# A change to a kernel

A Trainium2 kernel in Tile. Each change is traced through the code before it is run; then its result is given, and at the end why.

## The inputs

From the reference program:

~~~python
kernel_name = 'mk_hybrid_d2_jaxref_r8_9e3780'
~~~

The reference program's inputs, by name, type and shape:

~~~text
L0_attn_a_x: float32 [4, 256, 256]
L0_attn_a_Wk: float32 [256, 256]
L0_attn_a_bk: float32 [256]
L0_attn_a_Wv: float32 [256, 256]
L0_attn_a_bv: float32 [256]
L0_attn_a_Wr: float32 [256, 256]
L0_attn_a_br: float32 [256]
L0_attn_a_Wo: float32 [256, 256]
L0_attn_a_bo: float32 [256]
L0_attn_a_tmk: float32 [256]
L0_attn_a_tmv: float32 [256]
L0_attn_a_tmr: float32 [256]
L0_attn_a_u: float32 [256]
L0_attn_a_w: float32 [256]
L0_attn_b_in_proj_w: float32 [1160, 256]
L0_attn_b_conv_w: float32 [640, 4]
L0_attn_b_conv_b: float32 [640]
L0_attn_b_dt_bias: float32 [8]
L0_attn_b_A_log: float32 [8]
L0_attn_b_D: float32 [8]
L0_attn_b_norm_w: float32 [512]
L0_attn_b_out_proj_w: float32 [256, 512]
L0_ffn_wg: float32 [256, 8]
L0_ffn_W: float32 [8, 256, 256]
L0_ffn_b: float32 [8, 256]
L1_attn_a_Wq: float32 [256, 256]
L1_attn_a_Wk: float32 [256, 64]
L1_attn_a_Wv: float32 [256, 64]
L1_attn_a_Wo: float32 [256, 256]
L1_attn_a_bo: float32 [256]
L1_attn_b_Wq: float32 [256, 256]
L1_attn_b_Wkv: float32 [256, 128]
L1_attn_b_Wo: float32 [256, 256]
L1_attn_b_bo: float32 [256]
L1_ffn_router_w: float32 [32, 256]
L1_ffn_gate_w: float32 [32, 96, 256]
L1_ffn_up_w: float32 [32, 96, 256]
L1_ffn_down_w: float32 [32, 256, 96]
~~~

## The kernel

This version passes the check below.

~~~python
from contextlib import ExitStack
import concourse.bass as bass
import concourse.tile as tile
from concourse import mybir
from concourse.masks import make_identity
from concourse._compat import with_exitstack
F32 = mybir.dt.float32
I32 = mybir.dt.int32
U32 = mybir.dt.uint32
AF = mybir.ActivationFunctionType
ALU = mybir.AluOpType
AX = mybir.AxisListType
PSUM = bass.MemoryType.PSUM
P = 128
D = 256
NC = D // P
NG = 2
TG = 512
S = 256
NT = TG // P
E0 = 8
E1 = 32
I1 = 96
TOPK = 4
NH, HP, NS = 8, 64, 64
DI = NH * HP
AH, AG, AD = 16, 4, 16
NEG = -1e30
@with_exitstack
def two_blocks(ctx: ExitStack, tc: tile.TileContext, a: dict, out: bass.AP):
    nc = tc.nc
    const = ctx.enter_context(tc.tile_pool(name="const", bufs=1))
    small = ctx.enter_context(tc.tile_pool(name="small", bufs=3))
    com = ctx.enter_context(tc.tile_pool(name="com", bufs=2))
    ps = ctx.enter_context(tc.tile_pool(name="ps", bufs=5, space=PSUM))
    psa = ctx.enter_context(tc.tile_pool(name="psa", bufs=3, space=PSUM))
    def mm_tile(name, parts=P):
        return ps.tile([P, 512], F32, tag="mm", name=name)[:parts]
    def acc_tile(name):
        return psa.tile([P, 512], F32, tag="acc", name=name)
    def load(name, shape, pool, eng=None):
        t = pool.tile(shape, F32, tag=name, name=f"{name}_sb")
        (eng or nc.sync).dma_start(t, a[name])
        return t
    x = []
    xin = a["x"].rearrange("(g t p) d -> g p t d", g=NG, p=P)
    xout = out.rearrange("(g t p) d -> g p t d", g=NG, p=P)
    for g in range(NG):
        xg = const.tile([P, NT, D], F32, tag=f"x{g}", name=f"x{g}")
        for t in range(NT):
            nc.sync.dma_start(xg[:, t, :], xin[g, :, t, :])
        x.append(xg)
    ident = const.tile([P, P], F32, tag="ident", name="ident")
    make_identity(nc, ident)
    neghalf = const.tile([P, NT], F32, tag="neghalf", name="neghalf")
    nc.gpsimd.memset(neghalf, -0.5)
    vec = load("vec", [P, NC, 8], const, nc.scalar)
    row = const.tile([P, 3 * D + 3 * NH], F32, tag="row", name="row")
    nc.scalar.dma_start(row, a["row"].partition_broadcast(P))
    bo0, bo1a, bo1b = (row[:, i * D:(i + 1) * D] for i in range(3))
    dtb, alog, dres = (row[:, 3 * D + i * NH:3 * D + (i + 1) * NH] for i in range(3))
    def rsqrt(dst, src, n):
        nc.gpsimd.tensor_tensor(dst, src, neghalf[:, :n], ALU.pow)
    def layernorm_T(g, name, dst):
        xg = x[g]
        st = small.tile([P, NT, 6], F32, tag="bnst", name=f"st_{name}")
        mv = small.tile([P, NT, 2], F32, tag="bnmv", name=f"mv_{name}")
        for t in range(NT):
            nc.vector.bn_stats(st[:, t, :], xg[:, t, :])
            nc.vector.bn_aggr(mv[:, t, :], st[:, t, :])
        var = small.tile([P, NT], F32, tag="var", name=f"var_{name}")
        nc.vector.tensor_scalar(var, mv[:, :, 1], 1e-5, None, ALU.add)
        rstd = small.tile([P, NT], F32, tag="rstd", name=f"rstd_{name}")
        rsqrt(rstd, var, NT)
        xn = com.tile([P, NT, D], F32, tag="xn", name=f"xn_{name}")
        for t in range(NT):
            nc.vector.tensor_scalar(
                xn[:, t, :], xg[:, t, :], mv[:, t, 0:1], rstd[:, t:t + 1],
                ALU.subtract, ALU.mult)
        for c in range(NC):
            pt = mm_tile(f"pt_{name}_{c}")
            for t in range(NT):
                nc.tensor.transpose(
                    pt[:, t * P:(t + 1) * P], xn[:, t, c * P:(c + 1) * P], ident)
            d = dst(c)
            nc.scalar.copy(d, pt.rearrange("p (b s) -> p b s", b=2) if len(d.shape) == 3 else pt)
    def normed(g, name):
        xnT = com.tile([P, NC, TG], F32, tag="xnT", name=f"xnT_{name}")
        layernorm_T(g, name, lambda c: xnT[:, c, :])
        return xnT
    def project(dst, w, rhs, n=NC):
        for c in range(n):
            nc.tensor.matmul(dst, w(c), rhs(c), start=(c == 0), stop=(c == n - 1))
    def add_row(g, r):
        nc.gpsimd.tensor_tensor(
            x[g], x[g], r.unsqueeze(1).to_broadcast([P, NT, D]), ALU.add)
    def project_out(g, t, name, lhs, w, n):
        po = mm_tile(f"po_{name}_{t}")
        project(po[:, :D], lhs, w, n)
        nc.vector.tensor_tensor(x[g][:, t, :], po[:, :D], x[g][:, t, :], ALU.add)
    def l0_attn_a(pool, wpool):
        wk, wv, wr, wo = (
            load(n, [P, NC, D], wpool, nc.scalar if i % 2 else nc.sync)
            for i, n in enumerate(("L0a_Wk", "L0a_Wv", "L0a_Wr", "L0a_Wo")))
        tm = vec[:, :, 0:3]
        bk, bv, br, u, w = (vec[:, :, i] for i in range(3, 8))
        omt = const.tile([P, NC, 3], F32, tag="omt", name="omt")
        nc.vector.tensor_scalar(omt, tm, -1.0, 1.0, ALU.mult, ALU.add)
        bku = const.tile([P, NC], F32, tag="bku", name="bku")
        nc.vector.tensor_tensor(bku, bk, u, ALU.add)
        bkuw = const.tile([P, NC], F32, tag="bkuw", name="bkuw")
        nc.vector.tensor_tensor(bkuw, bku, w, ALU.subtract)
        negw = const.tile([P, NC], F32, tag="negw", name="negw")
        nc.vector.tensor_scalar(negw, w, -1.0, None, ALU.mult)
        mixed = []
        for g in range(NG):
            xp = pool.tile([P, NC, 2, S + 1], F32, tag="xp", name=f"xp_{g}")
            nc.gpsimd.memset(xp[:, :, :, 0:1], 0.0)
            layernorm_T(g, f"a0_{g}", lambda c: xp[:, c, :, 1:S + 1])
            add_row(g, bo0)
            mix = []
            for j in range(3):
                m = pool.tile([P, NC, 2, S], F32, tag=f"mix{j}", name=f"mix{j}_{g}")
                for c in range(NC):
                    tmp = pool.tile([P, 2, S], F32, tag="mixtmp", name=f"mixtmp_{g}_{j}_{c}")
                    nc.scalar.activation(
                        tmp, xp[:, c, :, 0:S], AF.Copy, scale=omt[:, c, j:j + 1])
                    nc.vector.scalar_tensor_tensor(
                        m[:, c], xp[:, c, :, 1:S + 1], tm[:, c, j:j + 1], tmp,
                        ALU.mult, ALU.add)
                m = m.rearrange("p c b s -> p c (b s)")
                if j == 2:
                    nc.scalar.activation(m, m, AF.Silu)
                mix.append(m)
            mixed.append(mix)
        for g in range(NG):
            mk, mv_, mr = mixed[g]
            yT = pool.tile([P, NC, TG], F32, tag="yT", name=f"yT_{g}")
            for e in range(NC):
                es = slice(e * P, (e + 1) * P)
                def new(n):
                    return pool.tile([P, 2, S], F32, tag=n, name=f"{n}_{g}_{e}")
                def flat(t):
                    return t.rearrange("p b s -> p (b s)")
                pk = mm_tile(f"pk_{g}_{e}")
                project(pk, lambda c: wk[:, c, es], lambda c: mk[:, c, :])
                top, low = new("top"), new("low")
                nc.vector.tensor_scalar(
                    flat(top), pk, bku[:, e:e + 1], w[:, e:e + 1], ALU.add, ALU.max)
                nc.vector.tensor_scalar(
                    flat(low), pk, bkuw[:, e:e + 1], 0.0, ALU.add, ALU.min)
                nc.scalar.activation(top, top, AF.Exp, bias=negw[:, e:e + 1], scale=-1.0)
                nc.scalar.activation(low, low, AF.Exp)
                pv = mm_tile(f"pv_{g}_{e}")
                project(pv, lambda c: wv[:, c, es], lambda c: mv_[:, c, :])
                ev = new("ev")
                nc.vector.scalar_tensor_tensor(
                    flat(ev), pv, bv[:, e:e + 1], flat(low), ALU.add, ALU.mult)
                sa, sb = new("sa"), new("sb")
                for b in range(2):
                    nc.vector.tensor_tensor_scan(
                        sa[:, b, :], top[:, b, :], ev[:, b, :], 0.0, ALU.mult, ALU.add)
                    nc.vector.tensor_tensor_scan(
                        sb[:, b, :], top[:, b, :], low[:, b, :], 0.0, ALU.mult, ALU.add)
                rb = new("rb")
                nc.vector.reciprocal(flat(rb), flat(sb))
                nc.gpsimd.tensor_tensor(sa, sa, rb, ALU.mult)
                pr = mm_tile(f"pr_{g}_{e}")
                project(pr, lambda c: wr[:, c, es], lambda c: mr[:, c, :])
                nc.vector.scalar_tensor_tensor(
                    yT[:, e, :], pr, br[:, e:e + 1], flat(sa), ALU.add, ALU.mult)
            for t in range(NT):
                project_out(g, t, f"a0_{g}", lambda c: yT[:, c, t * P:(t + 1) * P],
                            lambda c: wo[:, c, :], NC)
    def l0_ffn(name, wg, W, b, desc):
        for g in range(NG):
            xnT = normed(g, f"{name}_{g}")
            pl = mm_tile(f"pl_{name}_{g}")[:, :NT * E0].rearrange("p (t e) -> p t e", e=E0)
            for t in range(NT):
                project(pl[:, t, :], lambda c: xnT[:, c, t * P:(t + 1) * P],
                        lambda c: wg[:, c, :])
            def new(n, w=E0):
                return small.tile([P, NT, w], F32, tag=f"f0{n}", name=f"{n}_{name}_{g}")
            mx = new("mx", 1)
            nc.vector.tensor_reduce(mx, pl, AX.X, ALU.max)
            ls = new("ls")
            nc.vector.tensor_tensor(ls, pl, mx.to_broadcast([P, NT, E0]), ALU.subtract)
            ex = new("ex")
            nc.scalar.activation(ex, ls, AF.Exp)
            sm = new("sm", 1)
            nc.vector.tensor_reduce(sm, ex, AX.X, ALU.add)
            pm = new("pm", 1)
            nc.vector.tensor_reduce(pm, ex, AX.X, ALU.max)
            nc.vector.reciprocal(sm, sm)
            nc.vector.tensor_tensor(pm, pm, sm, ALU.mult)
            key = new("key")
            nc.vector.scalar_tensor_tensor(
                key, ls, 0.0, desc.unsqueeze(1).to_broadcast([P, NT, E0]),
                ALU.is_ge, ALU.mult)
            km = new("km", 1)
            nc.vector.tensor_reduce(km, key, AX.X, ALU.max)
            comb = new("comb")
            nc.vector.tensor_tensor(comb, key, km.to_broadcast([P, NT, E0]), ALU.is_equal)
            nc.vector.tensor_tensor(comb, comb, pm.to_broadcast([P, NT, E0]), ALU.mult)
            pc = mm_tile(f"pc_{name}_{g}", E0)
            for t in range(NT):
                nc.tensor.transpose(pc[:, t * P:(t + 1) * P], comb[:, t, :], ident)
            cT = small.tile([E0, TG], F32, tag="f0cT", name=f"cT_{name}_{g}")
            nc.scalar.copy(cT, pc)
            for t in range(NT):
                for pr in range(E0 // 2):
                    pe = mm_tile(f"pe_{name}_{g}_{t}_{pr}")
                    project(pe, lambda c: xnT[:, c, t * P:(t + 1) * P],
                            lambda c: W[:, c, pr * 512:(pr + 1) * 512])
                    for h in range(2):
                        e = 2 * pr + h
                        nc.vector.scalar_tensor_tensor(
                            x[g][:, t, :], pe[:, h * D:(h + 1) * D], comb[:, t, e:e + 1],
                            x[g][:, t, :], ALU.mult, ALU.add)
                project_out(g, t, f"{name}_{g}", lambda c: cT[:, t * P:(t + 1) * P],
                            lambda c: b, 1)
    def l0_attn_b(pool, win, wout, cw, nw, m384, strict, ones):
        negA = const.tile([P, NH], F32, tag="negA", name="negA")
        nc.scalar.activation(negA, alog, AF.Exp)
        nc.vector.tensor_scalar(negA, negA, -1.0, None, ALU.mult)
        tiles = [(DI + j * P, P) for j in range(4)] + [(2 * DI, NS), (2 * DI + NS, NS)]
        keep = []
        for g in range(NG):
            xnT = normed(g, f"b0_{g}")
            hT = []
            for j, (col, m) in enumerate(tiles):
                pcv = mm_tile(f"pcv_{g}_{j}", m)
                project(pcv, lambda c: win[:, c, col:col + m], lambda c: xnT[:, c, :])
                pcv = pcv.rearrange("p (b s) -> p b s", b=2)
                cv = pool.tile([P, 2, S], F32, tag=f"cv{j}", name=f"cv{j}_{g}")[:m]
                nc.scalar.activation(
                    cv, pcv, AF.Identity, scale=cw[:m, j, 3:4], bias=cw[:m, j, 4:5])
                for k in range(3):
                    sh = 3 - k
                    nc.vector.scalar_tensor_tensor(
                        cv[:, :, sh:], pcv[:, :, :S - sh], cw[:m, j, k:k + 1],
                        cv[:, :, sh:], ALU.mult, ALU.add)
                nc.scalar.activation(cv, cv, AF.Silu)
                hT.append(cv.rearrange("p b s -> p (b s)"))
            pd = mm_tile(f"pd_{g}")[:, :NT * NH].rearrange("p (t h) -> p t h", h=NH)
            sg = pool.tile([P, NT, DI], F32, tag="sg", name=f"sg_{g}")
            for t in range(NT):
                project(pd[:, t, :], lambda c: xnT[:, c, t * P:(t + 1) * P],
                        lambda c: win[:, c, 2 * DI + 2 * NS:])
            v = small.tile([P, NT, NH], F32, tag="dtv", name=f"dtv_{g}")
            nc.vector.tensor_tensor(
                v, pd, dtb.unsqueeze(1).to_broadcast([P, NT, NH]), ALU.add)
            for t in range(NT):
                pg = mm_tile(f"pg_{g}_{t}")
                project(pg, lambda c: xnT[:, c, t * P:(t + 1) * P], lambda c: win[:, c, :DI])
                nc.scalar.activation(sg[:, t, :], pg, AF.Silu)
            keep.append((hT, v, sg))
        steps = []
        for g in range(NG):
            v = keep[g][1]
            def new(n):
                return small.tile([P, NT, NH], F32, tag=f"dt{n}", name=f"dt{n}_{g}")
            z, w1, ln, eq, dt, ad = (new(n) for n in ("z", "w1", "ln", "eq", "dt", "ad"))
            nc.scalar.activation(z, v, AF.Abs)
            nc.scalar.activation(z, z, AF.Exp, scale=-1.0)
            nc.vector.tensor_scalar(w1, z, 1.0, None, ALU.add)
            nc.scalar.activation(ln, w1, AF.Ln)
            nc.vector.tensor_scalar(eq, w1, 1.0, None, ALU.is_equal)
            nc.vector.tensor_tensor(ln, ln, eq, ALU.add)
            nc.vector.scalar_tensor_tensor(w1, w1, -1.0, eq, ALU.add, ALU.add)
            nc.vector.reciprocal(w1, w1)
            nc.vector.tensor_tensor(ln, ln, w1, ALU.mult)
            nc.vector.tensor_tensor(ln, ln, z, ALU.mult)
            nc.vector.scalar_tensor_tensor(dt, v, 0.0, ln, ALU.max, ALU.add)
            nc.vector.tensor_tensor(
                ad, dt, negA.unsqueeze(1).to_broadcast([P, NT, NH]), ALU.mult)
            steps.append((dt, ad))
        for g in range(NG):
            hT, _, sg = keep[g]
            dt, ad = steps[g]
            hdt = pool.tile([P, NT, NH, HP], F32, tag="hdt", name=f"hdt_{g}")
            hd = pool.tile([P, NT, NH, HP], F32, tag="hd", name=f"hd_{g}")
            for t in range(NT):
                ph = mm_tile(f"ph_{g}_{t}")
                for j in range(4):
                    nc.tensor.transpose(
                        ph[:, j * P:(j + 1) * P], hT[j][:, t * P:(t + 1) * P], ident)
                ph = ph.rearrange("p (h q) -> p h q", h=NH)
                nc.vector.tensor_tensor(
                    hdt[:, t], ph, dt[:, t, :].unsqueeze(2).to_broadcast([P, NH, HP]), ALU.mult)
                nc.vector.tensor_tensor(
                    hd[:, t], ph, dres.unsqueeze(2).to_broadcast([P, NH, HP]), ALU.mult)
            for b in range(2):
                s0, s1 = b * S, b * S + P
                BT, CT = hT[4], hT[5]
                pG = mm_tile(f"pG_{g}_{b}")
                nc.tensor.matmul(pG[:, :S], BT[:, s0:s0 + P], CT[:, s0:s0 + S],
                                 start=True, stop=True)
                nc.tensor.matmul(pG[:, S:S + P], BT[:, s1:s1 + P], CT[:, s1:s1 + P],
                                 start=True, stop=True)
                Gm = pool.tile([P, S + P], F32, tag="Gm", name=f"Gm_{g}_{b}")
                nc.vector.tensor_tensor(Gm, pG[:, :S + P], m384, ALU.mult)
                pY = [acc_tile(f"pY{i}_{g}_{b}") for i in range(2)]
                def apply(h, L):
                    hs = slice(h * HP, (h + 1) * HP)
                    nc.tensor.matmul(pY[0][:, hs], L[:, :P], hdt[:, 2 * b, h, :],
                                     start=True, stop=True)
                    nc.tensor.matmul(pY[1][:, hs], L[:, P:S], hdt[:, 2 * b, h, :],
                                     start=True, stop=False)
                    nc.tensor.matmul(pY[1][:, hs], L[:, S:], hdt[:, 2 * b + 1, h, :],
                                     start=False, stop=True)
                behind = []
                for h in range(NH):
                    n = f"{g}_{b}_{h}"
                    au = pool.tile([P, S + P], F32, tag="au", name=f"au_{n}", bufs=4)
                    nc.gpsimd.tensor_scalar(
                        au[:, :S], m384[:, :S], ad[:, 2 * b, h:h + 1], None, ALU.mult)
                    nc.gpsimd.tensor_scalar(
                        au[:, S:], m384[:, S:], ad[:, 2 * b + 1, h:h + 1], None, ALU.mult)
                    pS = mm_tile(f"pS_{n}")
                    nc.tensor.matmul(pS[:, :S], strict, au[:, :S], start=True, stop=False)
                    nc.tensor.matmul(pS[:, P:S], ones, au[:, S:], start=False, stop=True)
                    nc.tensor.matmul(pS[:, S:S + P], strict, au[:, S:], start=True, stop=True)
                    L = pool.tile([P, S + P], F32, tag="L", name=f"L_{n}", bufs=4)
                    nc.scalar.activation(L, pS[:, :S + P], AF.Exp)
                    nc.vector.tensor_tensor(L, L, Gm, ALU.mult)
                    behind.append((h, L))
                    if len(behind) > 2:
                        apply(*behind.pop(0))
                for h, L in behind:
                    apply(h, L)
                ss = small.tile([P, 2], F32, tag="ss", name=f"ss_{g}_{b}")
                yf = pool.tile([P, 2, DI], F32, tag="yf", name=f"yf_{g}_{b}")
                for i in range(2):
                    t = 2 * b + i
                    nc.vector.tensor_tensor(
                        yf[:, i, :], pY[i], hd[:, t].rearrange("p h q -> p (h q)"), ALU.add)
                    nc.gpsimd.tensor_tensor(yf[:, i, :], yf[:, i, :], sg[:, t, :], ALU.mult)
                    sq = pool.tile([P, DI], F32, tag="sq", name=f"sq_{g}_{b}_{i}")
                    nc.scalar.activation(
                        sq, yf[:, i, :], AF.Square, accum_out=ss[:, i:i + 1])
                rs = small.tile([P, 2], F32, tag="rs", name=f"rs_{g}_{b}")
                nc.vector.tensor_scalar(ss, ss, 1.0 / DI, 1e-6, ALU.mult, ALU.add)
                rsqrt(rs, ss, 2)
                yfT = pool.tile([P, 4, S], F32, tag="yfT", name=f"yfT_{g}_{b}")
                for cc in range(2):
                    pt = mm_tile(f"pyt_{g}_{b}_{cc}")
                    for k in range(2):
                        c = 2 * cc + k
                        for i in range(2):
                            nc.tensor.transpose(
                                pt[:, k * S + i * P:k * S + (i + 1) * P],
                                yf[:, i, c * P:(c + 1) * P], ident)
                    for k in range(2):
                        c = 2 * cc + k
                        nc.scalar.activation(
                            yfT[:, c, :], pt[:, k * S:(k + 1) * S], AF.Copy,
                            scale=nw[:, c:c + 1])
                for i in range(2):
                    t = 2 * b + i
                    po = mm_tile(f"pob_{g}_{t}")
                    project(po[:, :D], lambda c: yfT[:, c, i * P:(i + 1) * P],
                            lambda c: wout[:, c, :], 4)
                    nc.vector.scalar_tensor_tensor(
                        x[g][:, t, :], po[:, :D], rs[:, i:i + 1], x[g][:, t, :],
                        ALU.mult, ALU.add)
    def l1_attn(name, pool, wq, wk, wv, wo, bo, head, biased):
        for g in range(NG):
            xnT = normed(g, f"{name}_{g}")
            add_row(g, bo)
            qT = pool.tile([P, AG, TG], F32, tag="qT", name=f"qT_{name}_{g}")
            for c in range(AH // AG):
                pq = mm_tile(f"pq_{name}_{g}_{c}")
                project(pq, lambda k: wq[:, k, c, :], lambda k: xnT[:, k, :])
                nc.scalar.activation(qT[:, c, :], pq, AF.Copy, scale=AD ** -0.5)
            pk = mm_tile(f"pk_{name}_{g}")
            project(pk, lambda k: wk[:, k, :], lambda k: xnT[:, k, :])
            kT = pool.tile([P, TG], F32, tag="kT", name=f"kT_{name}_{g}")
            nc.vector.tensor_copy(kT, pk)
            pv = mm_tile(f"pv_{name}_{g}")
            for t in range(NT):
                project(pv[:, t * 64:(t + 1) * 64], lambda k: xnT[:, k, t * P:(t + 1) * P],
                        lambda k: wv[:, k, :])
            v = pool.tile([P, NT, AG, AD], F32, tag="v", name=f"v_{name}_{g}")
            nc.vector.tensor_copy(
                v.rearrange("p t g d -> p (t g d)"), pv[:, :NT * AG * AD])
            def begin(b, qt):
                pctx = acc_tile(f"pctx_{name}_{g}_{b}_{qt}")
                rsum = small.tile([P, AH], F32, tag="rsum", name=f"rsum_{name}_{g}_{b}_{qt}")
                return pctx, rsum
            def weigh(b, qt, s, pctx, rsum):
                nk = qt + 1
                per = 4 // nk
                q0 = b * S + qt * P
                strip = slice(32 * s, 32 * s + 32)
                pr = pool.tile([P, 4, nk * P], F32, tag=f"pr{nk}",
                               name=f"pr_{name}_{g}_{b}_{qt}_{s}", bufs=4)
                nmx = small.tile([P, 4], F32, tag="nmx",
                                 name=f"nmx_{name}_{g}_{b}_{qt}_{s}", bufs=6)
                for c0 in range(0, 4, per):
                    n = f"{name}_{g}_{b}_{qt}_{s}_{c0}"
                    pS = mm_tile(f"pS_{n}").rearrange("p (c k) -> p c k", c=per)
                    for i in range(per):
                        nc.tensor.matmul(
                            pS[:, i, :], qT[strip, c0 + i, q0:q0 + P],
                            kT[strip, b * S:b * S + nk * P], start=True, stop=True)
                    biased(qt, s, c0, pr[:, c0:c0 + per, :], pS)
                    nc.vector.tensor_reduce(
                        nmx[:, c0:c0 + per], pr[:, c0:c0 + per, :], AX.X, ALU.max,
                        negate=True)
                for c in range(4):
                    h = head(c, s)
                    nc.scalar.activation(
                        pr[:, c, :], pr[:, c, :], AF.Exp, bias=nmx[:, c:c + 1],
                        accum_out=rsum[:, h:h + 1])
                return pr
            def gather(b, qt, s, pctx, pr):
                nk = qt + 1
                prT = []
                for kt in range(nk):
                    n = f"{name}_{g}_{b}_{qt}_{s}_{kt}"
                    pT = mm_tile(f"pT_{n}")
                    for c in range(4):
                        nc.tensor.transpose(
                            pT[:, c * P:(c + 1) * P], pr[:, c, kt * P:(kt + 1) * P], ident)
                    T = pool.tile([P, 4, P], F32, tag="prT", name=f"prT_{n}", bufs=4)
                    Tf = T.rearrange("p c q -> p (c q)")
                    if (s + kt) % 2:
                        nc.scalar.copy(Tf, pT)
                    else:
                        nc.vector.tensor_copy(Tf, pT)
                    prT.append(T)
                for c in range(4):
                    h = head(c, s)
                    for kt in range(nk):
                        nc.tensor.matmul(
                            pctx[:, h * AD:(h + 1) * AD], prT[kt][:, c, :],
                            v[:, 2 * b + kt, s, :], start=(kt == 0), stop=(kt == nk - 1))
            def finish(b, qt, pctx, rsum):
                n = f"{name}_{g}_{b}_{qt}"
                nc.vector.reciprocal(rsum, rsum)
                cx = pool.tile([P, AH, AD], F32, tag="cx", name=f"cx_{n}")
                nc.vector.tensor_tensor(
                    cx, pctx[:, :D].rearrange("p (h d) -> p h d", h=AH),
                    rsum.unsqueeze(2).to_broadcast([P, AH, AD]), ALU.mult)
                cxf = cx.rearrange("p h d -> p (h d)")
                pc = mm_tile(f"pcT_{n}")
                for c in range(NC):
                    nc.tensor.transpose(
                        pc[:, c * P:(c + 1) * P], cxf[:, c * P:(c + 1) * P], ident)
                cT = pool.tile([P, NC * P], F32, tag="cT", name=f"cT_{n}")
                nc.scalar.copy(cT, pc[:, :NC * P])
                project_out(g, 2 * b + qt, f"{name}_{g}", lambda c: cT[:, c * P:(c + 1) * P],
                            lambda c: wo[:, c, :], NC)
            behind = []
            def step():
                (b, qt, s, pctx, rsum), pr = behind.pop(0)
                gather(b, qt, s, pctx, pr)
                if s == AG - 1:
                    finish(b, qt, pctx, rsum)
            for b in range(2):
                for qt in range(2):
                    pctx, rsum = begin(b, qt)
                    for s in range(AG):
                        unit = (b, qt, s, pctx, rsum)
                        behind.append((unit, weigh(*unit)))
                        if len(behind) > 2:
                            step()
            while behind:
                step()
    def l1_ffn(name, pool, rw, gw, uw, dw, iota):
        work = []
        for g in range(NG):
            xnT = normed(g, f"{name}_{g}")
            pl = mm_tile(f"pl_{name}_{g}")[:, :NT * E1].rearrange("p (t e) -> p t e", e=E1)
            for t in range(NT):
                project(pl[:, t, :], lambda c: xnT[:, c, t * P:(t + 1) * P],
                        lambda c: rw[:, c, :])
            mx = small.tile([P, NT, 1], F32, tag="f1mx", name=f"mx_{name}_{g}")
            nc.vector.tensor_reduce(mx, pl, AX.X, ALU.max)
            ex = small.tile([P, NT, E1], F32, tag="f1ex", name=f"ex_{name}_{g}")
            nc.vector.tensor_tensor(ex, pl, mx.to_broadcast([P, NT, E1]), ALU.subtract)
            nc.scalar.activation(ex, ex, AF.Exp)
            m8 = small.tile([P, NT, 8], F32, tag="f1m8", name=f"m8_{name}_{g}")
            i8 = small.tile([P, NT, 8], U32, tag="f1i8", name=f"i8_{name}_{g}")
            for t in range(NT):
                nc.vector.max(m8[:, t, :], ex[:, t, :])
                nc.vector.max_index(i8[:, t, :], m8[:, t, :], ex[:, t, :])
            f8 = small.tile([P, NT, 8], F32, tag="f1f8", name=f"f8_{name}_{g}")
            nc.vector.tensor_copy(f8, i8)
            wt = small.tile([P, NT, E1], F32, tag="f1wt", name=f"wt_{name}_{g}")
            for t in range(NT):
                nc.vector.tensor_scalar(
                    wt[:, t, :], iota, f8[:, t, 0:1], None, ALU.is_equal)
                for j in range(1, TOPK):
                    nc.vector.scalar_tensor_tensor(
                        wt[:, t, :], iota, f8[:, t, j:j + 1], wt[:, t, :],
                        ALU.is_equal, ALU.add)
            nc.vector.tensor_tensor(wt, wt, ex, ALU.mult)
            sm = small.tile([P, NT, 1], F32, tag="f1sm", name=f"sm_{name}_{g}")
            nc.vector.tensor_reduce(sm, wt, AX.X, ALU.add)
            nc.vector.reciprocal(sm, sm)
            nc.vector.tensor_tensor(wt, wt, sm.to_broadcast([P, NT, E1]), ALU.mult)
            work.append((xnT, wt))
        def inner(g, e):
            xnT = work[g][0]
            pg = mm_tile(f"pg_{name}_{g}_{e}", I1)
            project(pg, lambda c: gw[:, c, e, :], lambda c: xnT[:, c, :])
            pu = mm_tile(f"pu_{name}_{g}_{e}", I1)
            project(pu, lambda c: uw[:, c, e, :], lambda c: xnT[:, c, :])
            h = pool.tile([P, TG], F32, tag="hf", name=f"h_{name}_{g}_{e}")[:I1]
            nc.scalar.activation(h, pg, AF.Silu)
            nc.vector.tensor_tensor(h, h, pu, ALU.mult)
            return h
        def outer(g, e, h):
            wt = work[g][1]
            for tt in range(NT // 2):
                po = acc_tile(f"pd_{name}_{g}_{e}_{tt}")
                for k in range(2):
                    t = 2 * tt + k
                    nc.tensor.matmul(
                        po[:, k * D:(k + 1) * D], h[:, t * P:(t + 1) * P], dw[:, e, :],
                        start=True, stop=True)
                for k in range(2):
                    t = 2 * tt + k
                    nc.vector.scalar_tensor_tensor(
                        x[g][:, t, :], po[:, k * D:(k + 1) * D], wt[:, t, e:e + 1],
                        x[g][:, t, :], ALU.mult, ALU.add)
        ahead = None
        for g in range(NG):
            for e in range(E1):
                h = inner(g, e)
                if ahead is not None:
                    outer(*ahead)
                ahead = (g, e, h)
        outer(*ahead)
    with ExitStack() as l0:
        w0 = l0.enter_context(tc.tile_pool(name="w0", bufs=1))
        with tc.tile_pool(name="a0", bufs=2) as pool:
            l0_attn_a(pool, w0)
        wg = load("L0f_wg", [P, NC, E0], w0, nc.scalar)
        eb = load("L0f_b", [E0, D], w0, nc.scalar)
        W = w0.tile([P, NC, E0 * D], F32, tag="L0f_W", name="L0f_W_sb")
        for pr in range(4):
            nc.sync.dma_start(W[:, :, pr * 512:(pr + 1) * 512], a["L0f_W"][:, :, pr * 512:(pr + 1) * 512])
        win = load("L0b_in", [P, NC, 2 * DI + 2 * NS + NH], w0)
        wout = load("L0b_out", [P, 4, D], w0)
        cw = load("L0b_conv", [P, 6, 5], w0, nc.scalar)
        nw = load("L0b_norm", [P, 4], w0, nc.scalar)
        di = w0.tile([P, E0], I32, tag="di", name="di")
        nc.gpsimd.iota(di, pattern=[[-1, E0]], base=E0, channel_multiplier=0)
        desc = w0.tile([P, E0], F32, tag="desc", name="desc")
        nc.vector.tensor_copy(desc, di)
        ones = w0.tile([P, P], F32, tag="ones", name="ones")
        nc.gpsimd.memset(ones, 1.0)
        m384 = w0.tile([P, S + P], F32, tag="m384", name="m384")
        nc.gpsimd.memset(m384, 1.0)
        for lo in (0, S):
            nc.gpsimd.affine_select(
                m384[:, lo:lo + P], m384[:, lo:lo + P], pattern=[[1, P]],
                compare_op=ALU.is_ge, fill=0.0, base=0, channel_multiplier=-1)
        strict = w0.tile([P, P], F32, tag="strict", name="strict")
        nc.gpsimd.affine_select(
            strict, ones, pattern=[[-1, P]], compare_op=ALU.is_gt, fill=0.0,
            base=0, channel_multiplier=1)
        wa, wb = (
            [load(f"L1{l}_Wq", [P, NC, AG, P], const), load(f"L1{l}_Wk", [P, NC, P], const),
             load(f"L1{l}_Wv", [P, NC, AG * AD], const), load(f"L1{l}_Wo", [P, NC, D], const)]
            for l in "ab")
        l0_ffn("f00", wg, W, eb, desc)
        with tc.tile_pool(name="b0", bufs=2) as pool:
            l0_attn_b(pool, win, wout, cw, nw, m384, strict, ones)
        l0_ffn("f01", wg, W, eb, desc)
    w1 = ctx.enter_context(tc.tile_pool(name="w1", bufs=1))
    act = ctx.enter_context(tc.tile_pool(name="act", bufs=2))
    rw = load("L1f_router", [P, NC, E1], w1)
    gw = w1.tile([P, NC, E1, I1], F32, tag="gw", name="gw")
    uw = w1.tile([P, NC, E1, I1], F32, tag="uw", name="uw")
    dw = w1.tile([I1, E1, D], F32, tag="dw", name="dw")
    for e in range(0, E1, 8):
        es = slice(e, e + 8)
        nc.sync.dma_start(gw[:, :, es, :], a["L1f_gate"][:, :, es, :])
        nc.sync.dma_start(uw[:, :, es, :], a["L1f_up"][:, :, es, :])
        nc.sync.dma_start(dw[:, es, :], a["L1f_down"][:, es, :])
    ii = w1.tile([P, S], I32, tag="ii", name="ii")
    nc.gpsimd.iota(ii[:, :E1], pattern=[[1, E1]], base=0, channel_multiplier=0)
    iota = w1.tile([P, E1], F32, tag="iota", name="iota")
    nc.vector.tensor_copy(iota, ii[:, :E1])
    cm = []
    for qt in range(2):
        n = (qt + 1) * P
        m = w1.tile([P, n], F32, tag=f"cm{qt}", name=f"cm{qt}")
        nc.gpsimd.memset(m, 0.0)
        nc.gpsimd.affine_select(
            m, m, pattern=[[-1, n]], compare_op=ALU.is_ge, fill=NEG,
            base=qt * P, channel_multiplier=1)
        cm.append(m)
    df = []
    for qt in range(2):
        n = (qt + 1) * P
        nc.gpsimd.iota(ii[:, :n], pattern=[[1, n]], base=-qt * P, channel_multiplier=-1)
        m = w1.tile([P, n], F32, tag=f"df{qt}", name=f"df{qt}")
        nc.vector.tensor_copy(m, ii[:, :n])
        nc.gpsimd.affine_select(
            m, m, pattern=[[-1, n]], compare_op=ALU.is_ge, fill=NEG,
            base=qt * P, channel_multiplier=1)
        df.append(m)
    def causal(qt, s, c0, to, of):
        nc.vector.tensor_tensor(
            to, of, cm[qt].unsqueeze(1).to_broadcast(list(to.shape)), ALU.add)
    def alibi(qt, s, c0, to, of):
        for i in range(to.shape[1]):
            slope = float((2.0 ** -0.5) ** ((c0 + i) * AG + s + 1))
            nc.vector.scalar_tensor_tensor(
                to[:, i, :], df[qt], slope, of[:, i, :], ALU.mult, ALU.add)
    l1_attn("a1", act, *wa, bo1a, lambda c, s: s * 4 + c, causal)
    l1_ffn("f10", act, rw, gw, uw, dw, iota)
    l1_attn("b1", act, *wb, bo1b, lambda c, s: c * AG + s, alibi)
    l1_ffn("f11", act, rw, gw, uw, dw, iota)
    for g in range(NG):
        for t in range(NT):
            nc.sync.dma_start(xout[g, :, t, :], x[g][:, t, :])
def _chunks(w, k=P):
    import numpy as np
    return np.ascontiguousarray(np.moveaxis(w.reshape(w.shape[0] // k, k, *w.shape[1:]), 1, 0))
def _layout(i):
    import numpy as np
    f = {}
    f["x"] = np.ascontiguousarray(i["L0_attn_a_x"].reshape(NG * TG, D))
    f["vec"] = _chunks(np.stack(
        [i[f"L0_attn_a_{n}"] for n in ("tmk", "tmv", "tmr", "bk", "bv", "br", "u", "w")], axis=1))
    f["row"] = np.concatenate(
        [i[n] for n in ("L0_attn_a_bo", "L1_attn_a_bo", "L1_attn_b_bo", "L0_attn_b_dt_bias",
                        "L0_attn_b_A_log", "L0_attn_b_D")])
    for n in ("Wk", "Wv", "Wr", "Wo"):
        f[f"L0a_{n}"] = _chunks(i[f"L0_attn_a_{n}"].T)
    f["L0f_wg"] = _chunks(i["L0_ffn_wg"])
    f["L0f_W"] = _chunks(i["L0_ffn_W"].transpose(2, 0, 1).reshape(D, E0 * D))
    f["L0f_b"] = i["L0_ffn_b"]
    f["L0b_in"] = _chunks(i["L0_attn_b_in_proj_w"].T)
    f["L0b_out"] = _chunks(i["L0_attn_b_out_proj_w"].T)
    f["L0b_norm"] = _chunks(i["L0_attn_b_norm_w"])
    cv = np.concatenate([i["L0_attn_b_conv_w"], i["L0_attn_b_conv_b"][:, None]], axis=1)
    conv = np.zeros((P, 6, 5), np.float32)
    conv[:, :4] = _chunks(cv[:DI])
    conv[:NS, 4] = cv[DI:DI + NS]
    conv[:NS, 5] = cv[DI + NS:]
    f["L0b_conv"] = conv
    def padded(w):
        p = np.zeros((*w.shape[:-1], 32), np.float32)
        p[..., :AD] = w
        return p
    wq = i["L1_attn_a_Wq"].reshape(D, AG, 4, AD).transpose(0, 2, 1, 3)
    f["L1a_Wq"] = _chunks(padded(wq).reshape(D, 4, P))
    f["L1a_Wk"] = _chunks(padded(i["L1_attn_a_Wk"].reshape(D, AG, AD)).reshape(D, P))
    f["L1a_Wv"] = _chunks(i["L1_attn_a_Wv"])
    f["L1a_Wo"] = _chunks(i["L1_attn_a_Wo"])
    f["L1b_Wq"] = _chunks(padded(i["L1_attn_b_Wq"].reshape(D, 4, AG, AD)).reshape(D, 4, P))
    kv = i["L1_attn_b_Wkv"]
    f["L1b_Wk"] = _chunks(padded(kv[:, :AG * AD].reshape(D, AG, AD)).reshape(D, P))
    f["L1b_Wv"] = _chunks(kv[:, AG * AD:])
    f["L1b_Wo"] = _chunks(i["L1_attn_b_Wo"])
    f["L1f_router"] = _chunks(i["L1_ffn_router_w"].T)
    f["L1f_gate"] = _chunks(i["L1_ffn_gate_w"].transpose(2, 0, 1))
    f["L1f_up"] = _chunks(i["L1_ffn_up_w"].transpose(2, 0, 1))
    f["L1f_down"] = i["L1_ffn_down_w"].transpose(2, 0, 1)
    return {n: np.ascontiguousarray(v) for n, v in f.items()}
def kernel(**inputs):
    import numpy as np
    import concourse.bacc as bacc
    from concourse.bass_utils import run_bass_kernel_spmd
    laid = _layout({n: np.asarray(v) for n, v in inputs.items()})
    nc = bacc.Bacc("TRN2", target_bir_lowering=False, num_devices=1)
    arrays, args = {}, {}
    for name, v in laid.items():
        arrays[f"in_{name}"] = v
        args[name] = nc.dram_tensor(
            f"in_{name}", v.shape, mybir.dt.from_np(v.dtype), kind="ExternalInput").ap()
    out = nc.dram_tensor("out_0", (NG * TG, D), F32, kind="ExternalOutput").ap()
    with tile.TileContext(nc) as tc:
        two_blocks(tc, args, out)
    r = run_bass_kernel_spmd(nc, [arrays], core_ids=[0])
    return r.results[0]["out_0"].reshape(4, S, D)
~~~

## The check

Each version is built for the chip and then run in the instruction-level simulator with its race detector on. The run must end, and the outputs must be finite and agree with the reference within bounds. A version can fail by a data race, a semaphore race, a deadlock, NaN or inf, wrong values, a read of memory that it has not written, or a refusal by the build. The simulator fills memory that was never written with NaN and refuses most reads of bytes that still belong to an earlier tile. Tile gives a tile its slot at its first write; tiles of one tag take their slots in the order in which the code first writes them, while other ready work may be reordered; a deadlock over slots is found when the kernel is built.

## Change 1, to the kernel above

~~~diff
--- before.py
+++ after.py
@@ -32,8 +32,8 @@
     const = ctx.enter_context(tc.tile_pool(name="const", bufs=1))
     small = ctx.enter_context(tc.tile_pool(name="small", bufs=3))
     com = ctx.enter_context(tc.tile_pool(name="com", bufs=2))
-    ps = ctx.enter_context(tc.tile_pool(name="ps", bufs=5, space=PSUM))
-    psa = ctx.enter_context(tc.tile_pool(name="psa", bufs=3, space=PSUM))
+    ps = ctx.enter_context(tc.tile_pool(name="ps", bufs=6, space=PSUM))
+    psa = ctx.enter_context(tc.tile_pool(name="psa", bufs=2, space=PSUM))
     def mm_tile(name, parts=P):
         return ps.tile([P, 512], F32, tag="mm", name=name)[:parts]
     def acc_tile(name):
@@ -364,7 +364,8 @@
                     nc.vector.scalar_tensor_tensor(
                         x[g][:, t, :], po[:, :D], rs[:, i:i + 1], x[g][:, t, :],
                         ALU.mult, ALU.add)
-    def l1_attn(name, pool, wq, wk, wv, wo, bo, head, biased):
+    def l1_attn(name, pool, wq, wk, wv, wo, bo, head, fix):
+        tri, zero, kaug, slope, vaug, nmx = fix
         for g in range(NG):
             xnT = normed(g, f"{name}_{g}")
             add_row(g, bo)
@@ -372,102 +373,114 @@
             for c in range(AH // AG):
                 pq = mm_tile(f"pq_{name}_{g}_{c}")
                 project(pq, lambda k: wq[:, k, c, :], lambda k: xnT[:, k, :])
-                nc.scalar.activation(qT[:, c, :], pq, AF.Copy, scale=AD ** -0.5)
+                if slope is None:
+                    nc.scalar.activation(qT[:, c, :], pq, AF.Copy, scale=AD ** -0.5)
+                else:
+                    nc.scalar.activation(
+                        qT[:, c, :], pq, AF.Identity, scale=AD ** -0.5, bias=slope[:, c:c + 1])
             pk = mm_tile(f"pk_{name}_{g}")
             project(pk, lambda k: wk[:, k, :], lambda k: xnT[:, k, :])
             kT = pool.tile([P, TG], F32, tag="kT", name=f"kT_{name}_{g}")
-            nc.vector.tensor_copy(kT, pk)
+            nc.vector.tensor_tensor(
+                kT.rearrange("p (b s) -> p b s", b=2), pk.rearrange("p (b s) -> p b s", b=2),
+                kaug.unsqueeze(1).to_broadcast([P, 2, S]), ALU.add)
             pv = mm_tile(f"pv_{name}_{g}")
             for t in range(NT):
                 project(pv[:, t * 64:(t + 1) * 64], lambda k: xnT[:, k, t * P:(t + 1) * P],
                         lambda k: wv[:, k, :])
-            v = pool.tile([P, NT, AG, AD], F32, tag="v", name=f"v_{name}_{g}")
+            v = vaug[g]
             nc.vector.tensor_copy(
-                v.rearrange("p t g d -> p (t g d)"), pv[:, :NT * AG * AD])
-            def begin(b, qt):
-                pctx = acc_tile(f"pctx_{name}_{g}_{b}_{qt}")
-                rsum = small.tile([P, AH], F32, tag="rsum", name=f"rsum_{name}_{g}_{b}_{qt}")
-                return pctx, rsum
-            def weigh(b, qt, s, pctx, rsum):
+                v[:, :, :, :AD],
+                pv[:, :NT * AG * AD].rearrange("p (t g d) -> p t g d", t=NT, g=AG))
+            def peak(u, b, qt):
+                n = f"{name}_{g}_{b}_{qt}"
                 nk = qt + 1
+                w = nk * P
+                q0 = b * S + qt * P
+                mx = nmx[u % len(nmx)]
                 per = 4 // nk
-                q0 = b * S + qt * P
-                strip = slice(32 * s, 32 * s + 32)
-                pr = pool.tile([P, 4, nk * P], F32, tag=f"pr{nk}",
-                               name=f"pr_{name}_{g}_{b}_{qt}_{s}", bufs=4)
-                nmx = small.tile([P, 4], F32, tag="nmx",
-                                 name=f"nmx_{name}_{g}_{b}_{qt}_{s}", bufs=6)
                 for c0 in range(0, 4, per):
-                    n = f"{name}_{g}_{b}_{qt}_{s}_{c0}"
-                    pS = mm_tile(f"pS_{n}").rearrange("p (c k) -> p c k", c=per)
+                    banks = [mm_tile(f"pS_{n}_{c0}_{s}") for s in range(AG)]
                     for i in range(per):
+                        for s in range(AG):
+                            strip = slice(32 * s, 32 * s + 32)
+                            nc.tensor.matmul(
+                                banks[s][:, i * w:(i + 1) * w], qT[strip, c0 + i, q0:q0 + P],
+                                kT[strip, b * S:b * S + w], start=True, stop=True)
+                    for s in range(AG):
+                        for i in range(per):
+                            junk = pool.tile([P, S], F32, tag="junk", name=f"junk_{n}_{c0}_{s}_{i}", bufs=1)
+                            col = 32 * s + AD
+                            nc.vector.tensor_tensor_reduce(
+                                out=junk[:, :w], in0=banks[s][:, i * w:(i + 1) * w],
+                                in1=tri[:, S - w:], scale=1.0, scalar=NEG, op0=ALU.add,
+                                op1=ALU.max, accum_out=mx[:, c0 + i, col:col + 1])
+                pT = mm_tile(f"pm_{n}")
+                for c in range(4):
+                    nc.tensor.transpose(pT[:, c * P:(c + 1) * P], mx[:, c, :], ident)
+                qm = pool.tile([P, AG, P], F32, tag="qm", name=f"qm_{n}")
+                nc.vector.tensor_tensor(
+                    qm, pT.rearrange("p (c q) -> p c q", c=AG), qT[:, :, q0:q0 + P], ALU.add)
+                return qm
+            def weigh(b, qt, qm):
+                n = f"{name}_{g}_{b}_{qt}"
+                pc = acc_tile(f"pctx_{n}")
+                for kt in range(qt + 1):
+                    k0 = b * S + kt * P
+                    banks = [mm_tile(f"pST_{n}_{kt}_{s}") for s in range(AG)]
+                    for s in range(AG):
+                        strip = slice(32 * s, 32 * s + 32)
                         nc.tensor.matmul(
-                            pS[:, i, :], qT[strip, c0 + i, q0:q0 + P],
-                            kT[strip, b * S:b * S + nk * P], start=True, stop=True)
-                    biased(qt, s, c0, pr[:, c0:c0 + per, :], pS)
-                    nc.vector.tensor_reduce(
-                        nmx[:, c0:c0 + per], pr[:, c0:c0 + per, :], AX.X, ALU.max,
-                        negate=True)
-                for c in range(4):
-                    h = head(c, s)
-                    nc.scalar.activation(
-                        pr[:, c, :], pr[:, c, :], AF.Exp, bias=nmx[:, c:c + 1],
-                        accum_out=rsum[:, h:h + 1])
-                return pr
-            def gather(b, qt, s, pctx, pr):
-                nk = qt + 1
-                prT = []
-                for kt in range(nk):
-                    n = f"{name}_{g}_{b}_{qt}_{s}_{kt}"
-                    pT = mm_tile(f"pT_{n}")
-                    for c in range(4):
-                        nc.tensor.transpose(
-                            pT[:, c * P:(c + 1) * P], pr[:, c, kt * P:(kt + 1) * P], ident)
-                    T = pool.tile([P, 4, P], F32, tag="prT", name=f"prT_{n}", bufs=4)
-                    Tf = T.rearrange("p c q -> p (c q)")
-                    if (s + kt) % 2:
-                        nc.scalar.copy(Tf, pT)
-                    else:
-                        nc.vector.tensor_copy(Tf, pT)
-                    prT.append(T)
-                for c in range(4):
-                    h = head(c, s)
-                    for kt in range(nk):
+                            banks[s], kT[strip, k0:k0 + P],
+                            qm[strip].rearrange("p c q -> p (c q)"), start=True, stop=True)
+                    ps_ = []
+                    for s in range(AG):
+                        pT = pool.tile([P, AG, P], F32, tag="pT", name=f"pT_{n}_{kt}_{s}", bufs=8)
+                        nc.scalar.activation(pT.rearrange("p c q -> p (c q)"), banks[s], AF.Exp)
+                        if kt == qt:
+                            nc.gpsimd.affine_select(
+                                pT, pT, pattern=[[0, AG], [1, P]], compare_op=ALU.is_ge,
+                                fill=zero, base=0, channel_multiplier=-1)
+                        ps_.append(pT)
+                    for s in range(AG):
                         nc.tensor.matmul(
-                            pctx[:, h * AD:(h + 1) * AD], prT[kt][:, c, :],
-                            v[:, 2 * b + kt, s, :], start=(kt == 0), stop=(kt == nk - 1))
-            def finish(b, qt, pctx, rsum):
+                            pc[32 * s:32 * s + 32, :], v[:, 2 * b + kt, s, :],
+                            ps_[s].rearrange("p c q -> p (c q)"),
+                            start=(kt == 0), stop=(kt == qt))
+                return pc
+            def finish(b, qt, pc):
                 n = f"{name}_{g}_{b}_{qt}"
-                nc.vector.reciprocal(rsum, rsum)
+                cu = pool.tile([P, AG, P], F32, tag="cu", name=f"cu_{n}")
+                nc.scalar.copy(cu.rearrange("p c q -> p (c q)"), pc)
+                pu = mm_tile(f"pu_{n}")
+                for c in range(AG):
+                    nc.tensor.transpose(pu[:, c * P:(c + 1) * P], cu[:, c, :], ident)
+                pu = pu.rearrange("p (c s e) -> p c s e", c=AG, s=AG)
+                rs = small.tile([P, AG, AG, 1], F32, tag="rs4", name=f"rs4_{n}")
+                nc.vector.reciprocal(rs, pu[:, :, :, AD:AD + 1])
                 cx = pool.tile([P, AH, AD], F32, tag="cx", name=f"cx_{n}")
+                order = "p (s c) d -> p c s d" if head(0, 1) == 4 else "p (c s) d -> p c s d"
                 nc.vector.tensor_tensor(
-                    cx, pctx[:, :D].rearrange("p (h d) -> p h d", h=AH),
-                    rsum.unsqueeze(2).to_broadcast([P, AH, AD]), ALU.mult)
+                    cx.rearrange(order, s=AG), pu[:, :, :, :AD],
+                    rs.to_broadcast([P, AG, AG, AD]), ALU.mult)
                 cxf = cx.rearrange("p h d -> p (h d)")
-                pc = mm_tile(f"pcT_{n}")
+                pcT = mm_tile(f"pcT_{n}")
                 for c in range(NC):
                     nc.tensor.transpose(
-                        pc[:, c * P:(c + 1) * P], cxf[:, c * P:(c + 1) * P], ident)
+                        pcT[:, c * P:(c + 1) * P], cxf[:, c * P:(c + 1) * P], ident)
                 cT = pool.tile([P, NC * P], F32, tag="cT", name=f"cT_{n}")
-                nc.scalar.copy(cT, pc[:, :NC * P])
+                nc.scalar.copy(cT, pcT[:, :NC * P])
                 project_out(g, 2 * b + qt, f"{name}_{g}", lambda c: cT[:, c * P:(c + 1) * P],
                             lambda c: wo[:, c, :], NC)
-            behind = []
-            def step():
-                (b, qt, s, pctx, rsum), pr = behind.pop(0)
-                gather(b, qt, s, pctx, pr)
-                if s == AG - 1:
-                    finish(b, qt, pctx, rsum)
-            for b in range(2):
-                for qt in range(2):
-                    pctx, rsum = begin(b, qt)
-                    for s in range(AG):
-                        unit = (b, qt, s, pctx, rsum)
-                        behind.append((unit, weigh(*unit)))
-                        if len(behind) > 2:
-                            step()
-            while behind:
-                step()
+            units = [(b, qt) for b in range(2) for qt in range(2)]
+            qms, pcs = {}, {}
+            for i in range(len(units) + 2):
+                if i < len(units):
+                    qms[i] = peak(i, *units[i])
+                if 0 <= i - 1 < len(units):
+                    pcs[i - 1] = weigh(*units[i - 1], qms.pop(i - 1))
+                if i >= 2:
+                    finish(*units[i - 2], pcs.pop(i - 2))
     def l1_ffn(name, pool, rw, gw, uw, dw, iota):
         work = []
         for g in range(NG):
@@ -586,36 +599,44 @@
     nc.gpsimd.iota(ii[:, :E1], pattern=[[1, E1]], base=0, channel_multiplier=0)
     iota = w1.tile([P, E1], F32, tag="iota", name="iota")
     nc.vector.tensor_copy(iota, ii[:, :E1])
-    cm = []
-    for qt in range(2):
-        n = (qt + 1) * P
-        m = w1.tile([P, n], F32, tag=f"cm{qt}", name=f"cm{qt}")
-        nc.gpsimd.memset(m, 0.0)
-        nc.gpsimd.affine_select(
-            m, m, pattern=[[-1, n]], compare_op=ALU.is_ge, fill=NEG,
-            base=qt * P, channel_multiplier=1)
-        cm.append(m)
-    df = []
-    for qt in range(2):
-        n = (qt + 1) * P
-        nc.gpsimd.iota(ii[:, :n], pattern=[[1, n]], base=-qt * P, channel_multiplier=-1)
-        m = w1.tile([P, n], F32, tag=f"df{qt}", name=f"df{qt}")
-        nc.vector.tensor_copy(m, ii[:, :n])
-        nc.gpsimd.affine_select(
-            m, m, pattern=[[-1, n]], compare_op=ALU.is_ge, fill=NEG,
-            base=qt * P, channel_multiplier=1)
-        df.append(m)
-    def causal(qt, s, c0, to, of):
-        nc.vector.tensor_tensor(
-            to, of, cm[qt].unsqueeze(1).to_broadcast(list(to.shape)), ALU.add)
-    def alibi(qt, s, c0, to, of):
-        for i in range(to.shape[1]):
-            slope = float((2.0 ** -0.5) ** ((c0 + i) * AG + s + 1))
-            nc.vector.scalar_tensor_tensor(
-                to[:, i, :], df[qt], slope, of[:, i, :], ALU.mult, ALU.add)
-    l1_attn("a1", act, *wa, bo1a, lambda c, s: s * 4 + c, causal)
+    tri = w1.tile([P, S], F32, tag="tri", name="tri")
+    nc.gpsimd.memset(tri, 0.0)
+    nc.gpsimd.affine_select(
+        tri, tri, pattern=[[-1, S]], compare_op=ALU.is_ge, fill=NEG, base=P,
+        channel_multiplier=1)
+    zero = nc.gpsimd.to_reg(0.0)
+    e16 = w1.tile([P, 1], F32, tag="e16", name="e16")
+    e17 = w1.tile([P, 1], F32, tag="e17", name="e17")
+    for e, r in ((e16, AD), (e17, AD + 1)):
+        nc.vector.tensor_reduce(
+            e, ident.rearrange("p (s r) -> p s r", s=AG)[:, :, r], AX.X, ALU.add)
+    nc.gpsimd.iota(ii, pattern=[[1, S]], base=0, channel_multiplier=0)
+    kaug = w1.tile([P, S], F32, tag="kaug", name="kaug")
+    nc.vector.tensor_copy(kaug, ii)
+    nc.vector.tensor_scalar(kaug, kaug, e17, e16, ALU.mult, ALU.subtract)
+    slope = w1.tile([P, AG], F32, tag="slope", name="slope")
+    nc.gpsimd.memset(slope, 0.0)
+    for c in range(4):
+        for s in range(AG):
+            nc.gpsimd.affine_select(
+                slope[:, c:c + 1], slope[:, c:c + 1], pattern=[[0, 1]],
+                compare_op=ALU.not_equal, fill=float((2.0 ** -0.5) ** (c * AG + s + 1)),
+                base=-(32 * s + AD + 1), channel_multiplier=1)
+    vaug, nmx = [], []
+    for g in range(NG):
+        t = w1.tile([P, NT, AG, 32], F32, tag=f"vaug{g}", name=f"vaug{g}")
+        nc.gpsimd.memset(t, 0.0)
+        nc.gpsimd.memset(t[:, :, :, AD:AD + 1], 1.0)
+        vaug.append(t)
+    for i in range(3):
+        t = w1.tile([P, AG, P], F32, tag=f"nmx{i}", name=f"nmx{i}")
+        nc.gpsimd.memset(t, 0.0)
+        nmx.append(t)
+    l1_attn("a1", act, *wa, bo1a, lambda c, s: s * 4 + c,
+            (tri, zero, kaug, None, vaug, nmx))
     l1_ffn("f10", act, rw, gw, uw, dw, iota)
-    l1_attn("b1", act, *wb, bo1b, lambda c, s: c * AG + s, alibi)
+    l1_attn("b1", act, *wb, bo1b, lambda c, s: c * AG + s,
+            (tri, zero, kaug, slope, vaug, nmx))
     l1_ffn("f11", act, rw, gw, uw, dw, iota)
     for g in range(NG):
         for t in range(NT):
~~~

### Trace

1. The diff in order.
- Pools: `ps` goes 5 to 6 banks, `psa` 3 to 2.
- `l1_attn` takes `fix`; in b1, `qT` gets a `slope` bias; `kT` gets `kaug` added; `v` becomes persistent `vaug[g]`.
- `peak`: four `pS` banks, `junk`, `mx` from `nmx`, a transpose bank, `qm`.
- `weigh`: transposed scores in four `mm` banks, `pT` (8 slots), Exp, an `affine_select` on the diagonal, then contexts in `pc` at partitions 32s.
- `finish`: `cu`, `pu`, `rs4`, `cx`, `pcT`, `cT`. The loop is three stages deep.
- Setup: `tri`, `zero`, `e16`, `e17`, `kaug`, `slope`, `vaug`, `nmx` replace `cm`, `df`, `causal` and `alibi`.

2. PSUM totals: 6 + 2 = 8 banks, exactly what exists. `acc` has two slots. In `l0_attn_b` both `pY` tiles of one (g, b) are live and are read by the `yf` adds before the next pair is written. In `l1_attn`, trip i=1 writes pc(0); trip 2 writes pc(1), then finishes 0; trip 3 writes pc(2) into the slot freed by 0; trip 5 only finishes 3. The peak is two live. `outer` in the FFN consumes each `po` before creating the next. No cycle over `acc`.

3. Slots of `mm`: in `peak` with qt=0, per=4, w=128, one group of four banks fills 4·128=512 columns. With qt=1, per=2, w=256, there are two groups, also 512 columns. Each bank is read by its reductions, which depend on `tri`, `mx` and the one slot of `junk`. Six slots cover four live banks plus the next ones in code order. In `weigh`, each bank is freed by its Exp, with eight `pT` slots for four live tiles. Deadlock closes.

4. Do row tiles meet in one PSUM bank? `banks[s]` belongs to strip s alone, in both `peak` and `weigh`, so four row tiles write four banks. The context matmuls have K=128 and write `pc[32 * s:32 * s + 32, :]`: four column tiles on disjoint quadrants of one bank, which the Trainium skill's PSUM page permits. For kt=0 `start` clears only the quadrant written; kt=1 then adds to all 512 columns of it. In `peak`, several starts share a bank, but each group is one complete matmul, and clearing bits leaves data.

5. Who writes each byte? `mx` is zeroed wholly, then columns 32s+16 are written for c 0..3 on every peak. `vaug` is zeroed, column 16 set to 1.0, columns 0..15 rewritten each g; 17..31 remain zero. All 128 partitions of `pc` are therefore written before `cu` copies them. `qm` covers all 128 partitions. `kaug` and `slope` are fully written. `ii` is refilled for 256 columns before its copy; its earlier read is ordered by Tile.

6. Masks and indices. `tri` keeps j ≤ 128+p. For qt=1 that is k ≤ q; for qt=0, `tri[:, 128:]` keeps k ≤ p. On `pT` the partition is k and the free index q, and `[[0, AG], [1, P]]` with multiplier -1 keeps q-k ≥ 0. Both are right.

7. Is the max subtracted with the right sign? `kaug` = k·e17 - e16, so row 32s+16 of `kT` is -1 and row 32s+17 is k; the padded weights give zero there. Transposing `mx[:, c, :]` puts the max on row 32s+16 of `qm`. The product is score + slope·k - max. In `peak`, row 16 of `qT` is 0 and contributes nothing. In a1 row 17 of `qT` is zero too. Dropping slope·q is constant per query and cancels. Slope rows use exponent c·AG+s+1, the old formula.

8. Heads and denominator: `pu[q, c, s, e]` has e=16 as the sum of weights. `head(0, 1) == 4` holds in a1 (s·4+c), and b1 gives 1, choosing (c s). The output views match `wo`.

9. Operand legality: the new GPSIMD calls touch only SBUF; VectorE reductions take one PSUM and one SBUF input; `rs4`, `cx` and `pu` views use three free dimensions. `zero` is a register fill made on the same engine; nothing printed contradicts its use. SBUF: the removed `pr1`, `pr2` and `prT` (32 KiB in all) exceed the new `pT` (16 KiB) and the small tiles, so space closes.

10. Can Exp overflow now that masking comes after it? The earlier code added NEG, took the max over masked values and only then exponentiated, so arguments were ≤ 0. Now the max covers k ≤ q only, while `nc.scalar.activation(pT..., banks[s], AF.Exp)` runs on the whole 128×128 block, future keys included. In a1 the excess is just a score difference. In b1, c=0, s=0 has slope 2^-0.5 = 0.7071. At qt=0, q=0, the max is s(0,0) + 0, the only allowed key. At k=127 the argument is s(0,127) - s(0,0) + 0.7071·127 = 89.80 plus the difference. The fp32 limit is ln(3.4028e38) = 88.72. Any difference above -1.08 gives inf; k=126 gives 89.10, needing only more than -0.37.

11. How often is it tried? Four sequences in b1, two diagonal blocks each, and in the second q=128, k=255 has the same gap of 127, less whatever the max over earlier keys adds. At q=0 in four sequences the max is a single score, so at least one overflow is very likely. Head 1, slope 0.5, reaches 63.5 and stays finite.

12. Does the inf reach the output? `affine_select` with `fill=zero` replaces future entries by selection, not multiplication, so 0·inf never arises and the context matmul sees zeros. The final values would then be right. But the inf sits in `pT` as an instruction's output in between, and the check names inf on the way as a failure. Whether every intermediate is inspected is not printed.

13. Weighing: banks, slots, masks, layout and written bytes all close. The one open place is the unmasked Exp in b1 head 0, almost certain to give inf in `pT` before the select removes it. The forecast is inf on the way; the residual chance of passing is that the intermediate inf is tolerated.

Verdict before the run: it produces NaN or inf (chance of passing: 36 in 100).

### Result

The version produced NaN or inf.

~~~text
NonfiniteError: dt.float32@pST_b1_0_0_0_0_0_4709_set:[[512, 128], [1, 512]]_acted has 5 nonfinite elements, 0.00762939453125%
~~~

## Trying a fix

Step 10 found this fault. The message names `pST_b1_0_0_0_0_0`: b1, g=0, b=0, qt=0, kt=0, s=0; its 5 nonfinite elements are of the 128×512 Exp result. A repair must bound the diagonal block's arguments before Exp without touching allowed keys.

~~~diff
--- before.py
+++ after.py
@@ -437,5 +437,10 @@
                     for s in range(AG):
                         pT = pool.tile([P, AG, P], F32, tag="pT", name=f"pT_{n}_{kt}_{s}", bufs=8)
-                        nc.scalar.activation(pT.rearrange("p c q -> p (c q)"), banks[s], AF.Exp)
+                        pf = pT.rearrange("p c q -> p (c q)")
+                        if kt == qt:
+                            nc.vector.tensor_scalar(pf, banks[s], 60.0, None, ALU.min)
+                            nc.scalar.activation(pf, pf, AF.Exp)
+                        else:
+                            nc.scalar.activation(pf, banks[s], AF.Exp)
                         if kt == qt:
                             nc.gpsimd.affine_select(
~~~

Allowed keys have arguments at most 0 up to rounding, so a minimum with 60.0 changes none of them; future keys give at most about 1.1e26 and are then replaced by zero. Blocks before the diagonal hold only allowed keys. No slot or bank is added, and each diagonal bank is freed by the VectorE read. The remaining risk is a value error in b1, which the earlier stop may have hidden. Chance of passing: 88 in 100.

The patched version passed the check.

The pass confirms that bounding the diagonal arguments at 60.0 before Exp removes the inf and that values agree; the patched version was not run on a chip. It cures the fault, since no inf is formed. It gives up the direct Exp from `banks[s]` on diagonal blocks, also in a1, where no slope is added. Adding a causal mask there instead would also bound the future keys.

## Why change 1 failed

The rule is the check's own: a version fails by NaN or inf, and the simulator applies it to the activation's result before `affine_select` replaces it. Before the change, `alibi` added NEG ahead of both the max and Exp, which kept every argument at or below 0. By the code, only k > q can overflow, and `fill=zero` replaces those entries before the context matmul, so a chip's output would likely be right (not run).

The trace in hindsight. The forecast was right. Step 10 decided it: it compared the Exp argument over future keys with the fp32 limit, and its numbers recount correctly. Step 11's 63.5 for slope 0.5 holds too.

Two side claims are false. Step 9's SBUF count is wrong: besides `pT` (16 KiB), the new `qm`, `cu`, `junk`, `vaug`, `nmx`, `tri` and `kaug` take 21 KiB, so the 32 KiB of `pr1`, `pr2` and `prT` do not exceed the new tiles. It comes out about even only with the removed `v`, `cm` and `df` (5 KiB), and the build accepted it. Step 12 says that the check names inf on the way as a failure, but the check's text says only NaN or inf.

Step 9 rests partly on a guess, "nothing printed contradicts its use", for the register fill; the patched version keeps that line and passes. The result settles step 12's open doubt for this Exp: the simulator inspects the activation's output although a later select overwrites it. The trace named no second fault, and the patched version's pass showed none.

To carry over. When a causal mask moves from before an exponential to after it, while the subtracted max still covers only allowed keys, bound the exponent's argument over the masked keys against the fp32 limit of 88.72: it is the score difference plus, where the scores carry a slope as in b1, the slope times the gap.
